# A change to a kernel

A Trainium2 kernel in Tile for eight cores. Each change is traced through the code before it is run; then its result is given, and at the end why.

## The inputs

From the reference program:

~~~python
kernel_name = 'mk_perceiver_d1_seqx_r2_0d6eca'
~~~

The reference program's inputs, by name, type and shape, before any split over the cores:

~~~text
x: bfloat16 [1, 256, 512]
ctx_1024: bfloat16 [1, 25088, 512]
L0_xattn_Wq: bfloat16 [512, 512]
L0_xattn_bq: bfloat16 [512]
L0_xattn_Wk: bfloat16 [512, 512]
L0_xattn_bk: bfloat16 [512]
L0_xattn_Wv: bfloat16 [512, 512]
L0_xattn_bv: bfloat16 [512]
L0_attn_w_in: bfloat16 [1536, 512]
L0_attn_kernel_offsets: bfloat16 [16, 16]
L0_attn_kernel_amplitudes: bfloat16 [16, 16]
L0_attn_kernel_sharpness: bfloat16 [16, 16]
L0_ffn_Wg: bfloat16 [512, 8]
L0_ffn_W1: bfloat16 [8, 512, 1024]
L0_ffn_W2: bfloat16 [8, 512, 1024]
L0_ffn_W3: bfloat16 [8, 1024, 512]
~~~

## The kernel

This version passes the check below. Parts that the changes do not touch are left out, as marked.

~~~python
from contextlib import ExitStack
import ml_dtypes
import numpy as np
import concourse.bass as bass
from concourse import mybir
BF = mybir.dt.bfloat16
F32 = mybir.dt.float32
ACT = mybir.ActivationFunctionType
ALU = mybir.AluOpType
AX = mybir.AxisListType
GROUPS = [list(range(8))]
EPS = 1e-5
NTILE = 49
SIZES = [1, 2, 2, 2] + [4] * 10 + [2]
MACROS = [(sum(SIZES[:i]), n) for i, n in enumerate(SIZES)]
def input_shard_spec():
    every = ("core_a", "core_b", "hbm")
    return {
        "ctx_1024": (None, "core_a", None),
        "L0_xattn_Wq": ("core_b", None),
        "L0_xattn_bq": ("core_b",),
        "L0_xattn_Wk": ("core_b", None),
# ... lines 23 to 48 left out
def kernel(tc, ins, outs):
    E = mybir.EngineType
    with tc.manual_schedule(engines={E.PE, E.DVE, E.Activation, E.SP, E.Pool}):
        _kernel(tc, ins, outs)
def _kernel(tc, ins, outs):
# ... lines 54 to 63 left out
    with ExitStack() as es:
        const = es.enter_context(tc.sbuf_pool(name="const", bufs=1))
        dram = es.enter_context(tc.tile_pool(name="dram", bufs=1, space=bass.MemoryType.DRAM))
        work = es.enter_context(tc.sbuf_pool(name="work", bufs=1))
# ... lines 68 to 70 left out
        def load_ctx(m):
            t0, nt = MACROS[m]
            ct = ct_pool.tile([128, 16, 128], BF, name="ct")
            for a in range(4):
                src = ctx[t0 * 128 : (t0 + nt) * 128, bass.ds(par, 1), a, :]
                nc.sync.dma_start(
                    out=ct[32 * a : 32 * a + 32, 0 : 4 * nt],
                    in_=src.rearrange("(t i) o d -> i (t o) d", i=32),
                )
            return ct
        cts = {}
        wk_n = const.tile([128, 2, 512], BF, name="wk_n")
        wv_n = const.tile([128, 2, 512], BF, name="wv_n")
        wq_n = const.tile([128, 2, 512], BF, name="wq_n")
        cbf = const.tile([128, 272], BF, name="cbf")
        xq = const.tile([128, 512], BF, name="xq")
        bq = const.tile([128, 2], BF, name="bq")
        def load_w(eng, dst, name):
            eng.dma_start(out=dst[:], in_=ins[name].rearrange("(t p) d -> p t d", p=128))
# ... lines 90 to 92 left out
        par = nc.sync.snap(nc.sync.partition_id() % 2)
        pid_g = nc.gpsimd.partition_id()
        rows = ins["ctx_1024"][0].rearrange("(n two) d -> n two d", two=2)
        def load_rows(m):
            t0, nt = MACROS[m]
            ct = ct_pool.tile([128, 4, 512], BF, name="ct")
            nc.sync.dma_start(
                out=ct[:, 0:nt],
                in_=rows[t0 * 128 : (t0 + nt) * 128, bass.ds(par, 1), :].rearrange("(t p) o d -> p (t o) d", p=128),
            )
            return ct
        cts[0] = load_rows(0)
        cts[1] = load_rows(1)
        load_w(nc.scalar, wv_n, "L0_xattn_Wv")
        cts[2] = load_rows(2)
        nc.sync.dma_start(out=xq[:], in_=xpar[:, bass.ds(par, 1), :].rearrange("n o d -> n (o d)"))
        load_w(nc.sync, wq_n, "L0_xattn_Wq")
        cts[3] = load_rows(3)
        cts[4] = load_ctx(4)
        cts[5] = load_ctx(5)
        with nc.allow_non_contiguous_dma(reason="256 bias values"):
            nc.sync.dma_start(out=bq[:], in_=ins["L0_xattn_bq"].rearrange("(f p) -> p f", p=128))
        ident = cbf[:, 0:128]
        flip = cbf[:, 128:256]
        sel_y = cbf[:, 256:272]
        zero = work.tile([128, 512], BF, name="zero")
        nc.vector.memset(zero[:], 0.0)
        tiny = work.tile([128, 1], F32, name="tiny")
        nc.scalar.activation(tiny[:], zero[:, 0:1], ACT.Exp)
        nhalf = const.tile([128, 1], F32, name="nhalf")
        ones = const.tile([128, 1], BF, name="ones")
        nc.gpsimd.memset(ones[:], 1.0)
        nc.gpsimd.memset(nhalf[:], -0.5)
        KT = const.tile([128, 2, NTILE * 128], BF, name="KT")
        V = const.tile([128, NTILE, 4, 65], BF, name="V")
        V2 = work.tile([128, 2, 2, 33], BF, name="V2")
        w1 = const.tile([128, 4, 1024], BF, name="w1")
        w2 = const.tile([128, 4, 1024], BF, name="w2")
        w3 = const.tile([128, 8, 512], BF, name="w3")
        xo = const.tile([128, 2, 512], BF, name="xo")
        bvb = const.tile([128, 512], BF, name="bvb")
        win_n = const.tile([128, 3, 2, 128], BF, name="win_n")
        tis = const.tile([32, 3], BF, name="tis")
        wg = const.tile([128, 4, 8], BF, name="wg")
        selx = const.tile([128, 16], BF, name="selx")
        hmask = const.tile([32, 2], F32, name="hmask")
        onehot = const.tile([128, 8], F32, name="onehot")
        xb = work.tile([128, 2, 512], F32, name="xb")
        rel = work.tile([32, 3, 256], F32, name="rel")
        tisf = work.tile([32, 3], F32, name="tisf")
        sq = rel[:].rearrange("p a b -> p (a b)")
        def misc_loads():
            nc.gpsimd.dma_start(out=cbf[:, 128:272], in_=bf_dram[:, 128:272])
            with nc.allow_non_contiguous_dma(reason="96 kernel values"):
                for i, k in enumerate(("offsets", "amplitudes", "sharpness")):
                    nc.gpsimd.dma_start(
                        out=tis[:, i : i + 1],
                        in_=ins[f"L0_attn_kernel_{k}"].rearrange("h (k o) -> (h k) o", o=1),
                    )
            nc.gpsimd.dma_start(out=wg[:], in_=ins["L0_ffn_Wg"].rearrange("(p c) e -> p c e", c=4))
            nc.gpsimd.dma_start(out=hmask[:], in_=mask_dram[:, :])
            nc.gpsimd.dma_start(out=selx[:], in_=selx_dram[bass.ds(pid_g, 1)].rearrange("o p f -> (o p) f"))
            nc.gpsimd.iota(
                rel[:],
                pattern=[[-1, 3], [-2, 256]],
                base=255,
                channel_multiplier=0,
                allow_small_or_imprecise_dtypes=True,
            )
            nc.gpsimd.dma_start(out=xo[:], in_=x[0].rearrange("(n two) d -> n two d", two=2))
            nc.gpsimd.dma_start(
                out=bvb[:], in_=ins["L0_xattn_bv"].rearrange("(o d) -> o d", o=1).to_broadcast([128, 512])
            )
            nc.gpsimd.dma_start(out=onehot[:], in_=eye_dram[bass.ds(pid_g, 1), :].to_broadcast([128, 8]))
            wi_view = w_in.rearrange("(g r t i) (a d) -> a g r i t d", g=3, r=8, t=2, a=4)
            for a in range(4):
                for g in range(3):
                    nc.gpsimd.dma_start(
                        out=win_n[32 * a : 32 * a + 32, g],
                        in_=wi_view[a, g, bass.ds(pid_g, 1)].rearrange("o i t d -> (o i) t d"),
                    )
            nc.gpsimd.tensor_copy(tisf[:], tis[:])
            nc.gpsimd.tensor_scalar(sq, sq, tisf[:, 0:1], None, ALU.subtract)
            nc.gpsimd.tensor_tensor(sq, sq, sq, ALU.mult)
            for p in range(2):
                nc.gpsimd.tensor_tensor(xb[:, p], xo[:, p], bvb[:], ALU.add)
        def layernorm_stats(src, tag):
            stats = work.tile([128, 6], F32, name=f"st_{tag}")
            nc.vector.bn_stats(out=stats[:], in_=src)
            mv = work.tile([128, 2], F32, name=f"mv_{tag}")
            nc.vector.bn_aggr(out=mv[:], in_=stats[:])
            rstd = work.tile([128, 1], F32, name=f"rs_{tag}")
            nc.vector.tensor_scalar(mv[:, 1:2], mv[:, 1:2], EPS, None, ALU.add)
            nc.gpsimd.tensor_tensor(rstd[:], mv[:, 1:2], nhalf[:], ALU.pow)
            return mv, rstd
        O_sb = work.tile([128, 260], BF, name="O_sb")
        wiT = work.tile([128, 4, 192], BF, name="wiT")
        Bt = work.tile([128, 2, 2, 3, 128], BF, name="Bt")
        nsh = work.tile([32, 1], F32, name="nsh")
        amp = work.tile([32, 2], F32, name="amp")
        ex = work.tile([32, 768], F32, name="ex")
        bhl = work.tile([2, 2, 768], BF, name="bhl")
        qT = work.tile([128, 2, 128], BF, name="qT")
        with ps1:
# ... lines 197 to 200 left out
            O = o_ps.tile([128, 260], F32, name="O")
            wkT = work.tile([128, 4, 256], BF, name="wkT")
            wvT = work.tile([128, 4, 256], BF, name="wvT")
            wqT = work.tile([128, 4, 256], BF, name="wqT")
            def copy(eng, dst, src):
                (eng.copy if eng is nc.scalar else eng.tensor_copy)(dst, src)
            def w_T(dst, src, eng):
                ps = kv_ps.tile([128, 4, 256], BF, name="kv")
                for c in range(4):
                    for f in range(2):
                        nc.tensor.transpose(ps[:, c, f * 128 : (f + 1) * 128], src[:, f, c::4], ident)
                copy(eng, dst[:], ps[:])
            def transpose_ctx(m):
                t0, nt = MACROS[m]
                cT = cT_pool.tile([128, 4, 512], BF, name="cT")
                nc.vector.transpose(
                    cT[:, :, 0 : nt * 128].rearrange("p c (t i) -> p c t i", i=32),
                    cts[m][:, 0 : 4 * nt].rearrange("p t (j c) -> p c t j", c=4),
                )
                return cT
            def transpose_rows(m, eng):
                t0, nt = MACROS[m]
                cT = cT_pool.tile([128, 4, 512], BF, name="cT")
                ps = kv_ps.tile([128, 4, 256], BF, name="kv")
                for t in range(nt):
                    for c in range(4):
                        nc.tensor.transpose(ps[:, c, t * 128 : (t + 1) * 128], cts[m][:, t, c::4], ident)
                copy(eng, cT[:, :, 0 : nt * 128], ps[:, :, 0 : nt * 128])
                return cT
            def project_k(m, f, eng):
                t0, nt = MACROS[m]
                n = nt * 128
                ps = kv_ps.tile([128, 512], F32, name="kv")
                for c in range(4):
                    nc.tensor.matmul(
                        ps[:, 0:n],
                        wkT[:, c, f * 128 : (f + 1) * 128],
                        cTs[m][:, c, 0:n],
                        start=(c == 0),
                        stop=(c == 3),
                    )
                copy(eng, KT[:, f, t0 * 128 : t0 * 128 + n], ps[:, 0:n])
            def project_v(m, j, eng):
                t0, nt = MACROS[m]
                k = min(2, nt - j)
                ps = kv_ps.tile([128, 512], F32, name="kv")
# ... lines 247 to 260 left out
            def scores(t0, k):
                s = s_ps.tile([128, 2, 512], F32, name="s")
                for i in range(k):
                    for f in range(2):
                        o = (i * 2 + f) * 128
                        tok = (t0 + i) * 128
                        for e in range(2):
                            r = slice(64 * e, 64 * e + 64)
                            nc.tensor.matmul(
                                s[:, e, o : o + 128], KT[r, f, tok : tok + 128], qT[r, f, :], start=True, stop=True
                            )
                pt = p_pool.tile([128, 2, 512], BF, name="pt")
                nc.scalar.activation(pt[:, :, 0 : k * 256], s[:, :, 0 : k * 256], ACT.Exp)
                return [(t0 + i, pt, i) for i in range(k)]
            def attend(tiles):
                for t, pt, i in tiles:
                    for h in range(4):
                        f, e = h // 2, h % 2
                        o = (i * 2 + f) * 128
                        nc.tensor.matmul(
                            O[:, h * 65 : (h + 1) * 65],
                            pt[:, e, o : o + 128],
                            V[:, t, h, :],
                            start=(t == 0 and h == 0),
                            stop=(t == NTILE - 1),
                            skip_group_check=True,
                        )
            warm = s_ps.tile([128, 2, 512], F32, name="s")
            def keep_warm(n):
                for i in range(n):
                    nc.tensor.matmul(warm[:, i % 2, :], zero[:, 0:128], zero[:], start=True, stop=True)
            act_e, dve = nc.scalar, nc.vector
            cTs = {}
            bq8 = work.tile([128, 2], F32, name="bq8")
            xqn = work.tile([128, 512], BF, name="xqn")
            xT = work.tile([128, 4, 128], BF, name="xT")
            to_score = [MACROS[m] for m in range(4)]
            to_attend = []
            def step(n=2):
                while to_attend:
                    attend(to_attend.pop(0))
                for _ in range(n):
                    if to_score:
                        to_attend.append(scores(*to_score.pop(0)))
            keep_warm(5)
            w_T(wkT, wk_n, dve)
            cTs[0] = transpose_rows(0, act_e)
            for f in range(2):
                project_k(0, f, act_e)
            cTs[1] = transpose_rows(1, dve)
            w_T(wvT, wv_n, act_e)
            for f in range(2):
                project_k(1, f, dve)
            mv, rstd = layernorm_stats(xq[:], "q")
            nc.gpsimd.memset(V[:, :, :, 64:65], 1.0)
            nc.gpsimd.memset(V2[:, :, :, 32:33], 1.0)
            nc.gpsimd.tensor_scalar(bq8[:], bq[:], 0.125, None, ALU.mult)
            misc_loads()
            cTs[2] = transpose_rows(2, dve)
            project_v(0, 0, act_e)
            project_v(1, 0, act_e)
            nc.vector.tensor_scalar(xqn[:], xq[:], mv[:, 0:1], rstd[:], ALU.subtract, ALU.mult)
            w_T(wqT, wq_n, act_e)
            for f in range(2):
                project_k(2, f, dve)
            xT_ps = kv_ps.tile([128, 4, 128], BF, name="kv")
# ... lines 327 to 332 left out
            for f in range(2):
                q_ps = kv_ps.tile([128, 512], F32, name="kv")
# ... lines 335 to 342 left out
                nc.scalar.activation(
                    qT[:, f, :], q_ps[:, 0:128], ACT.Identity, bias=bq8[:, f : f + 1], scale=0.125
                )
            for f in range(2):
# ... lines 347 to 350 left out
            for m in range(4, last - 1):
# ... lines 352 to 375 left out
                if m == 10:
                    for i in range(2):
                        bp = kv_ps.tile([128, 512], F32, name="kv")
# ... lines 379 to 384 left out
                    bscr = dram.tile([2, 2, 3, 256], BF, name="bscr")
# ... lines 386 to 396 left out
            step()
            to_score.append((t0, 2))
            project_v(m, 0, dve)
            project_v(m, 2, dve)
            step()
            for f in range(2):
                project_k(last, f, dve)
            to_score.append((t0 + 2, 2))
            step()
            final = scores(*MACROS[last])
# ... lines 407 to 420 left out
        def bank(shape, dtype, b, name):
            return ps.tile(shape, dtype, name=name, offset=2048 * b)
        recvO = work.tile([128, 8, 260], BF, name="recvO")
        with tc.collective(replica_groups=GROUPS, shared_outs=[recvO[:]], sems=1) as cc:
            (s,) = cc.sems
            inc = cc.remote_dma_broadcast_einops(recvO[:], O_sb[:], remote_sem=s, repeat="R p f -> S p R f")
            cc.wait_inc(s, inc, acquire=[recvO[:]])
        def dummy(n, b, rhs):
            w = bank([128, 512], F32, b, f"warm{b}")
            for i in range(n):
                nc.tensor.matmul(w[:], zero[:, 0:128], rhs, start=True, stop=True)
        dummy(8, 5, zero[:])
        x1 = late.tile([128, 2, 512], F32, name="x1")
        ls = work.tile([128, 4, 4], F32, name="ls")
        def transpose_xn(XT, xn, p, b, eng, tag):
            t_ps = bank([128, 4, 128], BF, b, f"t_ps_{tag}{p}")
            for c in range(4):
                nc.tensor.transpose(t_ps[:, c, :], xn[:, p, c::4], ident)
            copy_to(eng, XT[:, :, 128 * p : 128 * p + 128], t_ps[:])
        def copy_to(eng, dst, src):
            (eng.copy if eng is nc.scalar else eng.tensor_copy)(dst, src)
        def normalise(eng, dst, src, mv, rstd, tag):
            if eng is nc.scalar:
                nmr = work.tile([128, 1], F32, name=f"nmr_{tag}")
                nc.gpsimd.tensor_scalar(nmr[:], mv[:, 0:1], rstd[:], -1.0, ALU.mult, ALU.mult)
                eng.activation(dst, src, ACT.Identity, bias=nmr[:], scale=rstd[:])
            else:
                eng.tensor_scalar(dst, src, mv[:, 0:1], rstd[:], ALU.subtract, ALU.mult)
        bad = const.tile([1, 1], mybir.dt.int32, name="bad")
        def check_sums():
            ok = work.tile([128, 2, 16], F32, name="ok")
            okb = work.tile([128, 16], BF, name="okb")
            lsf = ls[:].rearrange("q a b -> q (a b)")
            nc.vector.tensor_scalar(ok[:, 0], lsf, 1e-20, None, ALU.is_ge)
            nc.vector.tensor_scalar(ok[:, 1], lsf, 1e25, None, ALU.is_le)
            nc.vector.tensor_tensor(okb[:], ok[:, 0], ok[:, 1], ALU.mult)
            n_ps = bank([1, 16], F32, 7, "n_ps")
            nc.tensor.matmul(n_ps[:], ones[:], okb[:], start=True, stop=True)
            cnt = work.tile([1, 1], F32, name="cnt")
            nc.vector.tensor_reduce(cnt[:], n_ps[:], AX.X, ALU.add)
            nc.vector.tensor_scalar(bad[:], cnt[:], 2047.5, None, ALU.is_lt)
        def shifted_attention():
            chunks = [(t, min(4, NTILE - t)) for t in range(0, NTILE, 4)]
            mc = late.tile([128, 4, len(chunks)], F32, name="mc")
            m4 = late.tile([128, 4], F32, name="m4")
            n4 = late.tile([128, 4], F32, name="n4")
            send = late.tile([128, 264], F32, name="send")
            recv = late.tile([128, 8, 264], F32, name="recv")
            def chunk_scores(h, i):
                t, k = chunks[i]
                r = slice(64 * (h % 2), 64 * (h % 2) + 64)
                sp = bank([128, 512], F32, i % 2, "slow_s")
                nc.tensor.matmul(
                    sp[:, 0 : 128 * k],
                    qT[r, h // 2, :],
                    KT[r, h // 2, 128 * t : 128 * (t + k)],
                    start=True,
                    stop=True,
                )
                return sp
            for h in range(4):
                for i, (t, k) in enumerate(chunks):
                    sp = chunk_scores(h, i)
                    nc.vector.tensor_reduce(mc[:, h, i : i + 1], sp[:, 0 : 128 * k], AX.X, ALU.max)
            nc.vector.tensor_reduce(m4[:], mc[:], AX.X, ALU.max)
            nc.vector.tensor_scalar(n4[:], m4[:], -1.0, None, ALU.mult)
            o_ps = bank([128, 4, 65], F32, 4, "slow_o")
            for h in range(4):
                for i, (t, k) in enumerate(chunks):
                    sp = chunk_scores(h, i)
                    pe = hg_sb.tile([128, 512], BF, name="pe")
                    nc.scalar.activation(pe[:, 0 : 128 * k], sp[:, 0 : 128 * k], ACT.Exp, bias=n4[:, h : h + 1])
                    tp = bank([128, 4, 128], BF, 2 + i % 2, "slow_t")
                    for j in range(k):
                        nc.tensor.transpose(tp[:, j, :], pe[:, 128 * j : 128 * j + 128], ident)
                    pT = hg_sb.tile([128, 4, 128], BF, name="pT")
                    nc.vector.tensor_copy(pT[:, 0:k], tp[:, 0:k])
                    for j in range(k):
                        nc.tensor.matmul(
# ... lines 500 to 503 left out
                            stop=(t + j == NTILE - 1),
                            skip_group_check=True,
                        )
            nc.vector.tensor_copy(send[:, 0:260].rearrange("p (h d) -> p h d", h=4), o_ps[:])
# ... lines 508 to 515 left out
            w = late.tile([128, 2, 4, 4], F32, name="w")
            top = late.tile([128, 4, 4], F32, name="wtop")
            den = late.tile([128, 4, 4], F32, name="wden")
            tmp = late.tile([128, 4, 64], F32, name="wtmp")
            nc.vector.tensor_tensor(top[:], mx[0], mx[1], ALU.max)
            for a in range(2):
                nc.vector.tensor_tensor(w[:, a], mx[a], top[:], ALU.subtract)
            nc.scalar.activation(w[:], w[:], ACT.Exp)
            nc.vector.tensor_tensor(den[:], w[:, 0], part[0][:, :, :, 64], ALU.mult)
            nc.vector.tensor_tensor(top[:], w[:, 1], part[1][:, :, :, 64], ALU.mult)
            nc.vector.tensor_tensor(den[:], den[:], top[:], ALU.add)
            nc.vector.reciprocal(den[:], den[:])
            for a in range(2):
                nc.vector.tensor_tensor(w[:, a], w[:, a], den[:], ALU.mult)
            for p in range(2):
                for g in range(2):
                    xv = x1[:, p, 256 * g : 256 * g + 256].rearrange("q (h d) -> q h d", h=4)
                    nc.vector.tensor_copy(xv, xb[:, p, 256 * g : 256 * g + 256].rearrange("q (h d) -> q h d", h=4))
                    for a in range(2):
                        wv = w[:, a, 2 * g + p].rearrange("q (h o) -> q h o", o=1).to_broadcast([128, 4, 64])
                        nc.vector.tensor_tensor(tmp[:], part[a][:, 2 * g + p, :, 0:64], wv, ALU.mult)
                        nc.vector.tensor_tensor(xv, xv, tmp[:], ALU.add)
        def layers(fast):
            if fast:
                os_ps = [bank([128, 2, 256], F32, p, f"os_ps{p}") for p in range(2)]
                for p in range(2):
                    for g in range(2):
                        for a in range(2):
                            nc.tensor.matmul(
                                os_ps[p][:, g, :],
                                ident,
                                recvO[:, 4 * a + 2 * g + p, 0:256],
                                start=(g == 0 and a == 0),
                                stop=(a == 1),
                                skip_group_check=True,
                            )
            L = [bank([128, 2, 256], F32, 3 + h, f"L{h}") for h in range(2)]
            for h in range(2):
                for l in range(2):
                    for p in range(2):
                        nc.tensor.matmul(
                            L[h][:, p, :],
                            flip,
                            Bt[:, l, h, 1 - p : 3 - p, :],
                            start=(l == 0 and p == 0),
                            stop=False,
                            skip_group_check=True,
                        )
            if fast:
                rl = work.tile([128, 4, 4], F32, name="rl")
                nc.vector.tensor_tensor(ls[:], recvO[:, 0:4, 256:260], recvO[:, 4:8, 256:260], ALU.add)
                nc.vector.reciprocal(rl[:], ls[:])
                rlv = rl[:].rearrange("q (g p) h -> q p g h", p=2)
                for g in range(2):
                    for h in range(4):
                        nc.scalar.activation(
                            x1[:, 1, 256 * g + 64 * h : 256 * g + 64 * h + 64],
                            os_ps[1][:, g, 64 * h : 64 * h + 64],
                            ACT.Identity,
                            scale=rlv[:, 1, g, h : h + 1],
                        )
                for g in range(2):
                    for h in range(4):
                        c = slice(256 * g + 64 * h, 256 * g + 64 * h + 64)
                        nc.vector.scalar_tensor_tensor(
                            x1[:, 0, c],
                            os_ps[0][:, g, 64 * h : 64 * h + 64],
                            rlv[:, 0, g, h : h + 1],
                            xb[:, 0, c],
                            ALU.mult,
                            ALU.add,
                        )
            XT = late.tile([128, 4, 256], BF, name="XT")
            xn = late.tile([128, 2, 512], BF, name="xn")
            mv0, rstd0 = layernorm_stats(x1[:, 0], "a0")
            if fast:
                nc.vector.tensor_tensor(x1[:, 1], x1[:, 1], xb[:, 1], ALU.add)
            normalise(nc.scalar, xn[:, 0], x1[:, 0], mv0, rstd0, "a0")
            mv1, rstd1 = layernorm_stats(x1[:, 1], "a1")
            normalise(nc.vector, xn[:, 1], x1[:, 1], mv1, rstd1, "a1")
            transpose_xn(XT, xn, 0, 2, nc.scalar, "a")
            transpose_xn(XT, xn, 1, 7, nc.vector, "a")
            ao = work.tile([128, 2, 64], BF, name="ao")
            qk_ps = bank([64, 2, 256], F32, 5, "qk_ps")
            v_ps = bank([128, 2, 64], F32, 6, "v_ps")
            qk = late.tile([64, 2, 256], BF, name="qk")
            for i, g in enumerate((2, 0)):
                for c in range(4):
                    nc.tensor.matmul(
                        qk_ps[:, i, :], wiT[:, c, 64 * g : 64 * g + 64], XT[:, c, :], start=(c == 0), stop=(c == 3)
                    )
            nc.scalar.mul(qk[:, 0, :], qk_ps[:, 0, :], float(1.0 / np.sqrt(32.0)))
            nc.vector.tensor_copy(qk[:, 1, :], qk_ps[:, 1, :])
            for t in range(2):
                for c in range(4):
                    nc.tensor.matmul(
                        v_ps[:, t, :],
                        XT[:, c, 128 * t : 128 * t + 128],
                        wiT[:, c, 64:128],
                        start=(c == 0),
                        stop=(c == 3),
                    )
            for p in range(2):
                for h in range(2):
                    r = slice(32 * h, 32 * h + 32)
                    nc.tensor.matmul(
                        L[h][:, p, :],
                        qk[r, 0, 128 * p : 128 * p + 128],
                        qk[r, 1, :],
                        start=False,
                        stop=True,
                        skip_group_check=True,
                    )
            nm = work.tile([128, 2, 2], F32, name="nm")
            P2 = late.tile([128, 2, 2, 256], BF, name="P2")
            PT = late.tile([128, 2, 2, 2, 128], BF, name="PT")
            ra = work.tile([128, 2, 2, 1], F32, name="ra")
            recvA = work.tile([128, 2, 8, 64], BF, name="recvA")
            for p in range(2):
                for h in range(2):
                    nc.vector.tensor_reduce(nm[:, p, h : h + 1], L[h][:, p, :], AX.X, ALU.max, negate=True)
                    nc.scalar.activation(P2[:, p, h, :], L[h][:, p, :], ACT.Exp, bias=nm[:, p, h : h + 1])
            nc.vector.tensor_copy(V2[:, :, :, 0:32], v_ps[:].rearrange("p t (h d) -> p t h d", h=2))
            with tc.collective(replica_groups=GROUPS, shared_outs=[recvA[:]], sems=2) as cc:
                for p in range(2):
                    PT_ps = bank([128, 2, 2, 128], BF, p, f"PT_ps{p}")
                    for h in range(2):
                        for t in range(2):
                            nc.tensor.transpose(PT_ps[:, h, t, :], P2[:, p, h, 128 * t : 128 * t + 128], ident)
                    nc.vector.tensor_copy(PT[:, p], PT_ps[:])
                    a_ps = bank([128, 2, 33], F32, 2 if p == 0 else 7, f"a_ps{p}")
                    for h in range(2):
                        for t in range(2):
                            nc.tensor.matmul(a_ps[:, h, :], PT[:, p, h, t, :], V2[:, t, h, :], start=(t == 0), stop=(t == 1))
                    nc.vector.reciprocal(ra[:, p], a_ps[:, :, 32:33])
                    nc.vector.tensor_tensor(
                        ao[:, p].rearrange("q (h d) -> q h d", h=2),
                        a_ps[:, :, 0:32],
                        ra[:, p].to_broadcast([128, 2, 32]),
                        ALU.mult,
                    )
                    inc = cc.remote_dma_broadcast_einops(
                        recvA[:, p], ao[:, p], remote_sem=cc.sems[p], repeat="R p f -> S p R f"
                    )
                for p in range(2):
                    cc.wait_inc(cc.sems[p], inc, acquire=[recvA[:, p]])
            if fast:
                dummy(8, 5, zero[:])
            x2 = late.tile([128, 2, 512], F32, name="x2")
            XT2 = late.tile([128, 4, 256], BF, name="XT2")
            xn2 = late.tile([128, 2, 512], BF, name="xn2")
            x2h = late.tile([128, 2, 512], BF, name="x2h")
            x2l = late.tile([128, 2, 512], BF, name="x2l")
            yb = late.tile([128, 2, 512], BF, name="yb")
            act = late.tile([128, 2, 8, 128], BF, name="act")
            recv3 = work.tile([128, 2, 512], BF, name="recv3")
            fin = work.tile([16, 2, 512], BF, name="fin")
            fall = work.tile([16, 2, 8, 512], BF, name="fall")
            def residual(p, eng):
                eng.tensor_tensor(
                    x2[:, p].rearrange("q (r f) -> q r f", r=8),
                    x1[:, p].rearrange("q (r f) -> q r f", r=8),
                    recvA[:, p],
                    ALU.add,
                )
            def halves(p):
                nc.gpsimd.tensor_copy(x2h[:, p], x2[:, p])
                nc.gpsimd.tensor_tensor(x2l[:, p], x2[:, p], x2h[:, p], ALU.subtract)
            lgs = []
            def gate(p):
                if p == 0:
                    lgs.append(bank([128, 2, 8], F32, 6, "lg_ps"))
                lg_ps = lgs[0][:, p, :]
                for c in range(4):
                    nc.tensor.matmul(
                        lg_ps, XT2[:, c, 128 * p : 128 * p + 128], wg[:, c, :], start=(c == 0), stop=(c == 3)
                    )
                g = work.tile([128, 32], F32, name=f"gate{p}")
                top, own8, own, dd, de = g[:, 0:8], g[:, 8:16], g[:, 16:17], g[:, 18:20], g[:, 20:22]
                nc.vector.max(top, lg_ps)
                nc.vector.tensor_tensor(own8, lg_ps, onehot[:], ALU.mult)
                nc.vector.tensor_reduce(own, own8, AX.X, ALU.add)
                nc.vector.tensor_scalar(dd[:, 1:2], top[:, 1:2], top[:, 0:1], None, ALU.subtract)
                nc.vector.tensor_scalar(dd[:, 0:1], own, top[:, 0:1], None, ALU.subtract)
                nc.scalar.activation(de, dd, ACT.Exp)
                den, msk, cmb = g[:, 22:23], g[:, 24:25], g[:, 26:27]
                nc.vector.tensor_tensor(msk, own, top[:, 1:2], ALU.is_ge)
                nc.vector.tensor_scalar(den, de[:, 1:2], 1.0, None, ALU.add)
                nc.vector.scalar_tensor_tensor(msk, msk, 0.5, de[:, 0:1], ALU.mult, ALU.mult)
                nc.vector.reciprocal(den, den)
                nc.vector.tensor_tensor(cmb, msk, den, ALU.mult)
                return cmb
            def hidden(p, k):
                hg = bank([128, 2, 2, 128], F32, k, f"hg{p}{k}")
                for i, w in enumerate((w1, w2)):
                    for jj in range(2):
                        j = 2 * k + jj
                        for c in range(4):
                            nc.tensor.matmul(
                                hg[:, i, jj, :],
                                w[:, c, 128 * j : 128 * j + 128],
                                XT2[:, c, 128 * p : 128 * p + 128],
                                start=(c == 0),
                                stop=(c == 3),
                            )
                sl = hg_sb.tile([128, 2, 128], F32, name="sl")
                nc.scalar.activation(sl[:], hg[:, 0], ACT.Tanh, scale=0.5)
                s2 = hg_sb.tile([128, 2, 128], F32, name="s2")
                nc.vector.scalar_tensor_tensor(s2[:], sl[:], 1.0, hg[:, 0], ALU.add, ALU.mult)
                nc.vector.tensor_tensor(act[:, p, 2 * k : 2 * k + 2, :], s2[:], hg[:, 1], ALU.mult)
            def experts_out(p, cmb):
                y_ps = bank([128, 512], F32, 4 + p, f"y_ps{p}")
                for j in range(8):
                    nc.tensor.matmul(y_ps[:], act[:, p, j, :], w3[:, j, :], start=(j == 0), stop=(j == 7))
                nc.vector.tensor_scalar(yb[:, p, :], y_ps[:], cmb, None, ALU.mult)
            def reduce_y(p):
                with tc.collective(replica_groups=GROUPS, shared_outs=[recv3[:, p]], sems=1) as cc:
                    inc = cc.remote_dma_broadcast_einops(
                        recv3[:, p], yb[:, p], remote_sem=cc.sems[0], rearrange="R (S q) f -> S (R q) f"
                    )
                    cc.wait_inc(cc.sems[0], inc, acquire=[recv3[:, p]])
            def residual_own(p):
                f_ps = bank([16, 512], F32, 7 if p == 0 else 0, f"f_ps{p}")
                for i, v in enumerate((x2h, x2l)):
                    nc.tensor.matmul(f_ps[:], selx[:], v[:, p, :], start=(i == 0), stop=False)
                return f_ps
            def finish(p, f_ps, eng):
                nc.tensor.matmul(f_ps[:], sel_y, recv3[:, p, :], start=False, stop=True)
                copy_to(eng, fin[:, p], f_ps[:])
                with tc.collective(replica_groups=GROUPS, shared_outs=[fall[:, p]], sems=1) as cc:
                    inc = cc.remote_dma_broadcast_einops(
                        fall[:, p], fin[:, p], remote_sem=cc.sems[0], repeat="R p f -> S p R f"
                    )
                    cc.wait_inc(cc.sems[0], inc, acquire=[fall[:, p]])
                ov = out[0].rearrange("(r q two) d -> two q r d", r=8, two=2)
                nc.sync.dma_start(out=ov[p], in_=fall[:, p])
            residual(0, nc.vector)
            mv0, rstd0 = layernorm_stats(x2[:, 0], "f0")
            normalise(nc.vector, xn2[:, 0], x2[:, 0], mv0, rstd0, "f0")
            transpose_xn(XT2, xn2, 0, 6, nc.scalar, "f")
            residual(1, nc.gpsimd)
            mv1, rstd1 = layernorm_stats(x2[:, 1], "f1")
            normalise(nc.scalar, xn2[:, 1], x2[:, 1], mv1, rstd1, "f1")
            for p in range(2):
                halves(p)
            if fast:
                check_sums()
            hidden(0, 0)
            hidden(0, 1)
            transpose_xn(XT2, xn2, 1, 5, nc.scalar, "f")
            cmb0 = gate(0)
            hidden(0, 2)
            hidden(0, 3)
            cmb1 = gate(1)
            hidden(1, 0)
            experts_out(0, cmb0)
            f0 = residual_own(0)
            reduce_y(0)
            hidden(1, 1)
            hidden(1, 2)
            finish(0, f0, nc.scalar)
            hidden(1, 3)
            experts_out(1, cmb1)
            f1 = residual_own(1)
            reduce_y(1)
            flag = None
            if fast:
                flag = nc.values_load(bad[0:1, 0:1], min_val=0, max_val=1)
            finish(1, f1, nc.vector)
            return flag
        flag = layers(True)
        with tc.If(flag > 0):
            shifted_attention()
            layers(False)
~~~

## The check

Each version is built for the chip and then run in the instruction-level simulator with its race detector on. The run must end, and the outputs must be finite and agree with the reference within bounds. A version can fail by a data race, a semaphore race, a deadlock, NaN or inf, wrong values, a read of memory that it has not written, or a refusal by the build. The simulator fills memory that was never written with NaN and refuses most reads of bytes that still belong to an earlier tile. Tile gives a tile its slot at its first write; tiles of one tag take their slots in the order in which the code first writes them, while other ready work may be reordered; a deadlock over slots is found when the kernel is built.

## Change 1, to the kernel above

~~~diff
--- before.py
+++ after.py
@@ -120,6 +120,8 @@
         tiny = work.tile([128, 1], F32, name="tiny")
         nc.scalar.activation(tiny[:], zero[:, 0:1], ACT.Exp)
         nhalf = const.tile([128, 1], F32, name="nhalf")
+        shift = const.tile([128, 1], F32, name="shift")
+        nc.gpsimd.memset(shift[:], -30.0)
         ones = const.tile([128, 1], BF, name="ones")
         nc.gpsimd.memset(ones[:], 1.0)
         nc.gpsimd.memset(nhalf[:], -0.5)
@@ -176,15 +178,21 @@
             nc.gpsimd.tensor_tensor(sq, sq, sq, ALU.mult)
             for p in range(2):
                 nc.gpsimd.tensor_tensor(xb[:, p], xo[:, p], bvb[:], ALU.add)
-        def layernorm_stats(src, tag):
-            stats = work.tile([128, 6], F32, name=f"st_{tag}")
-            nc.vector.bn_stats(out=stats[:], in_=src)
-            mv = work.tile([128, 2], F32, name=f"mv_{tag}")
-            nc.vector.bn_aggr(out=mv[:], in_=stats[:])
-            rstd = work.tile([128, 1], F32, name=f"rs_{tag}")
-            nc.vector.tensor_scalar(mv[:, 1:2], mv[:, 1:2], EPS, None, ALU.add)
-            nc.gpsimd.tensor_tensor(rstd[:], mv[:, 1:2], nhalf[:], ALU.pow)
-            return mv, rstd
+        def layernorm_stats(srcs):
+            res = []
+            raw = []
+            for src, tag in srcs:
+                stats = work.tile([128, 6], F32, name=f"st_{tag}")
+                nc.vector.bn_stats(out=stats[:], in_=src)
+                raw.append(stats)
+            for stats, (src, tag) in zip(raw, srcs):
+                mv = work.tile([128, 2], F32, name=f"mv_{tag}")
+                nc.vector.bn_aggr(out=mv[:], in_=stats[:])
+                rstd = work.tile([128, 1], F32, name=f"rs_{tag}")
+                nc.vector.tensor_scalar(mv[:, 1:2], mv[:, 1:2], EPS, None, ALU.add)
+                nc.gpsimd.tensor_tensor(rstd[:], mv[:, 1:2], nhalf[:], ALU.pow)
+                res.append((mv, rstd))
+            return res
         O_sb = work.tile([128, 260], BF, name="O_sb")
         wiT = work.tile([128, 4, 192], BF, name="wiT")
         Bt = work.tile([128, 2, 2, 3, 128], BF, name="Bt")
@@ -270,7 +278,7 @@
                                 s[:, e, o : o + 128], KT[r, f, tok : tok + 128], qT[r, f, :], start=True, stop=True
                             )
                 pt = p_pool.tile([128, 2, 512], BF, name="pt")
-                nc.scalar.activation(pt[:, :, 0 : k * 256], s[:, :, 0 : k * 256], ACT.Exp)
+                nc.scalar.activation(pt[:, :, 0 : k * 256], s[:, :, 0 : k * 256], ACT.Exp, bias=shift[:])
                 return [(t0 + i, pt, i) for i in range(k)]
             def attend(tiles):
                 for t, pt, i in tiles:
@@ -311,7 +319,7 @@
             w_T(wvT, wv_n, act_e)
             for f in range(2):
                 project_k(1, f, dve)
-            mv, rstd = layernorm_stats(xq[:], "q")
+            ((mv, rstd),) = layernorm_stats([(xq[:], "q")])
             nc.gpsimd.memset(V[:, :, :, 64:65], 1.0)
             nc.gpsimd.memset(V2[:, :, :, 32:33], 1.0)
             nc.gpsimd.tensor_scalar(bq8[:], bq[:], 0.125, None, ALU.mult)
@@ -451,8 +459,8 @@
             ok = work.tile([128, 2, 16], F32, name="ok")
             okb = work.tile([128, 16], BF, name="okb")
             lsf = ls[:].rearrange("q a b -> q (a b)")
-            nc.vector.tensor_scalar(ok[:, 0], lsf, 1e-20, None, ALU.is_ge)
-            nc.vector.tensor_scalar(ok[:, 1], lsf, 1e25, None, ALU.is_le)
+            nc.vector.tensor_scalar(ok[:, 0], lsf, 1e-28, None, ALU.is_ge)
+            nc.vector.tensor_scalar(ok[:, 1], lsf, 1e30, None, ALU.is_le)
             nc.vector.tensor_tensor(okb[:], ok[:, 0], ok[:, 1], ALU.mult)
             n_ps = bank([1, 16], F32, 7, "n_ps")
             nc.tensor.matmul(n_ps[:], ones[:], okb[:], start=True, stop=True)
@@ -538,7 +546,7 @@
         def layers(fast):
             if fast:
                 os_ps = [bank([128, 2, 256], F32, p, f"os_ps{p}") for p in range(2)]
-                for p in range(2):
+                for p in (1, 0):
                     for g in range(2):
                         for a in range(2):
                             nc.tensor.matmul(
@@ -549,18 +557,20 @@
                                 stop=(a == 1),
                                 skip_group_check=True,
                             )
-            L = [bank([128, 2, 256], F32, 3 + h, f"L{h}") for h in range(2)]
-            for h in range(2):
-                for l in range(2):
-                    for p in range(2):
+            L = [bank([128, 2, 256], F32, 3 + p, f"L{p}") for p in range(2)]
+            for p in range(2):
+                for h in range(2):
+                    for l in range(2):
                         nc.tensor.matmul(
-                            L[h][:, p, :],
+                            L[p][:, h, :],
                             flip,
                             Bt[:, l, h, 1 - p : 3 - p, :],
-                            start=(l == 0 and p == 0),
+                            start=(l == 0 and h == 0),
                             stop=False,
                             skip_group_check=True,
                         )
+            if fast:
+                dummy(12, 6, zero[:])
             if fast:
                 rl = work.tile([128, 4, 4], F32, name="rl")
                 nc.vector.tensor_tensor(ls[:], recvO[:, 0:4, 256:260], recvO[:, 4:8, 256:260], ALU.add)
@@ -574,25 +584,19 @@
                             ACT.Identity,
                             scale=rlv[:, 1, g, h : h + 1],
                         )
-                for g in range(2):
-                    for h in range(4):
-                        c = slice(256 * g + 64 * h, 256 * g + 64 * h + 64)
-                        nc.vector.scalar_tensor_tensor(
-                            x1[:, 0, c],
-                            os_ps[0][:, g, 64 * h : 64 * h + 64],
-                            rlv[:, 0, g, h : h + 1],
-                            xb[:, 0, c],
-                            ALU.mult,
-                            ALU.add,
-                        )
+                nc.vector.tensor_tensor(
+                    x1[:, 0].rearrange("q (g h d) -> q g h d", g=2, h=4),
+                    os_ps[0][:].rearrange("q g (h d) -> q g h d", h=4),
+                    rlv[:, 0].rearrange("q g (h o) -> q g h o", o=1).to_broadcast([128, 2, 4, 64]),
+                    ALU.mult,
+                )
+                for p in range(2):
+                    nc.vector.tensor_tensor(x1[:, p], x1[:, p], xb[:, p], ALU.add)
             XT = late.tile([128, 4, 256], BF, name="XT")
             xn = late.tile([128, 2, 512], BF, name="xn")
-            mv0, rstd0 = layernorm_stats(x1[:, 0], "a0")
-            if fast:
-                nc.vector.tensor_tensor(x1[:, 1], x1[:, 1], xb[:, 1], ALU.add)
-            normalise(nc.scalar, xn[:, 0], x1[:, 0], mv0, rstd0, "a0")
-            mv1, rstd1 = layernorm_stats(x1[:, 1], "a1")
-            normalise(nc.vector, xn[:, 1], x1[:, 1], mv1, rstd1, "a1")
+            st = layernorm_stats([(x1[:, p], f"a{p}") for p in range(2)])
+            normalise(nc.scalar, xn[:, 0], x1[:, 0], *st[0], "a0")
+            normalise(nc.vector, xn[:, 1], x1[:, 1], *st[1], "a1")
             transpose_xn(XT, xn, 0, 2, nc.scalar, "a")
             transpose_xn(XT, xn, 1, 7, nc.vector, "a")
             ao = work.tile([128, 2, 64], BF, name="ao")
@@ -615,11 +619,12 @@
                         start=(c == 0),
                         stop=(c == 3),
                     )
+            nc.vector.tensor_copy(V2[:, :, :, 0:32], v_ps[:].rearrange("p t (h d) -> p t h d", h=2))
             for p in range(2):
                 for h in range(2):
                     r = slice(32 * h, 32 * h + 32)
                     nc.tensor.matmul(
-                        L[h][:, p, :],
+                        L[p][:, h, :],
                         qk[r, 0, 128 * p : 128 * p + 128],
                         qk[r, 1, :],
                         start=False,
@@ -633,16 +638,17 @@
             recvA = work.tile([128, 2, 8, 64], BF, name="recvA")
             for p in range(2):
                 for h in range(2):
-                    nc.vector.tensor_reduce(nm[:, p, h : h + 1], L[h][:, p, :], AX.X, ALU.max, negate=True)
-                    nc.scalar.activation(P2[:, p, h, :], L[h][:, p, :], ACT.Exp, bias=nm[:, p, h : h + 1])
-            nc.vector.tensor_copy(V2[:, :, :, 0:32], v_ps[:].rearrange("p t (h d) -> p t h d", h=2))
+                    nc.vector.tensor_reduce(nm[:, p, h : h + 1], L[p][:, h, :], AX.X, ALU.max, negate=True)
+                    nc.scalar.activation(P2[:, p, h, :], L[p][:, h, :], ACT.Exp, bias=nm[:, p, h : h + 1])
+            if fast:
+                dummy(4, 6, zero[:])
             with tc.collective(replica_groups=GROUPS, shared_outs=[recvA[:]], sems=2) as cc:
                 for p in range(2):
                     PT_ps = bank([128, 2, 2, 128], BF, p, f"PT_ps{p}")
                     for h in range(2):
                         for t in range(2):
                             nc.tensor.transpose(PT_ps[:, h, t, :], P2[:, p, h, 128 * t : 128 * t + 128], ident)
-                    nc.vector.tensor_copy(PT[:, p], PT_ps[:])
+                    copy_to(nc.vector if p == 0 else nc.scalar, PT[:, p], PT_ps[:])
                     a_ps = bank([128, 2, 33], F32, 2 if p == 0 else 7, f"a_ps{p}")
                     for h in range(2):
                         for t in range(2):
@@ -660,7 +666,7 @@
                 for p in range(2):
                     cc.wait_inc(cc.sems[p], inc, acquire=[recvA[:, p]])
             if fast:
-                dummy(8, 5, zero[:])
+                dummy(15, 5, zero[:])
             x2 = late.tile([128, 2, 512], F32, name="x2")
             XT2 = late.tile([128, 4, 256], BF, name="XT2")
             xn2 = late.tile([128, 2, 512], BF, name="xn2")
@@ -750,16 +756,14 @@
                 ov = out[0].rearrange("(r q two) d -> two q r d", r=8, two=2)
                 nc.sync.dma_start(out=ov[p], in_=fall[:, p])
             residual(0, nc.vector)
-            mv0, rstd0 = layernorm_stats(x2[:, 0], "f0")
+            ((mv0, rstd0),) = layernorm_stats([(x2[:, 0], "f0")])
             normalise(nc.vector, xn2[:, 0], x2[:, 0], mv0, rstd0, "f0")
             transpose_xn(XT2, xn2, 0, 6, nc.scalar, "f")
             residual(1, nc.gpsimd)
-            mv1, rstd1 = layernorm_stats(x2[:, 1], "f1")
+            ((mv1, rstd1),) = layernorm_stats([(x2[:, 1], "f1")])
             normalise(nc.scalar, xn2[:, 1], x2[:, 1], mv1, rstd1, "f1")
             for p in range(2):
                 halves(p)
-            if fast:
-                check_sums()
             hidden(0, 0)
             hidden(0, 1)
             transpose_xn(XT2, xn2, 1, 5, nc.scalar, "f")
@@ -768,6 +772,8 @@
             hidden(0, 3)
             cmb1 = gate(1)
             hidden(1, 0)
+            if fast:
+                check_sums()
             experts_out(0, cmb0)
             f0 = residual_own(0)
             reduce_y(0)
~~~

### Trace

**Step 1. Hunks in order.**
- `shift`: new [128,1] F32 tile in `const`, memset on GpSimd to -30.0.
- `layernorm_stats`: takes a list and issues every `bn_stats` before any `bn_aggr`. Four call sites are adapted.
- `scores`: the Exp takes `bias=shift[:]`.
- `check_sums`: bounds become 1e-28 and 1e30, and the call moves behind `hidden(1, 0)` (PSUM bank 7, `bad`).
- `os_ps` matmuls: the p order is reversed (banks 0 and 1).
- `L`: indexed by p instead of h; banks 3 and 4; the inner index is now h.
- `dummy(12, 6, ...)` and `dummy(4, 6, ...)` added on bank 6; `dummy(8, 5)` becomes `dummy(15, 5)`.
- x1: eight `scalar_tensor_tensor` become one broadcast multiply plus two adds of `xb`.
- The V2 copy moves ahead of the q·k matmuls.
- The PT copy for p = 1 goes to ScalarE.

**Step 2. `shift` and the Exp.** Is the bias written under its name before the first read? `nc.gpsimd.memset(shift[:], -30.0)` precedes `scores` in the code, the tile is tracked, and a [128,1] F32 SBUF bias is a legal pointer operand. The numbers: exp(-30) is about 9.4e-14, so a sum over 6272 tokens with scores near zero is about 6e-10. bf16 and F32 both hold that. The ratio of O to its sum is unchanged by the factor, because columns 256:260 of `recvO` carry the same one (the packing itself is in left-out lines). 6e-10 lies inside [1e-28, 1e30]. This one closes.

**Step 3. `layernorm_stats`.** With two sources, `st_a0` and `st_a1` are separately named tiles, as are `mv_*` and `rs_*`. `zip(raw, srcs)` pairs each stats tile with its tag. The single-source calls unpack `((mv, rstd),)` from a list of one pair. `*st[0]` gives `mv, rstd` in `normalise`'s order. The results are the same as before.

**Step 4. x1.** `rlv` is "q p g h"; `rlv[:, 0]` is [128,2,4], broadcast to [128,2,4,64]. `os_ps[0]` is [128,2,256], viewed as [128,2,4,64]. Each operand has three free dimensions, and only `os_ps[0]` is in PSUM, so the Trainium skill's limit of one PSUM tensor input to a VectorE instruction holds. Is `xb` added twice to p = 1? The old add under `if fast` is deleted, and the new loop adds it once for each p, inside the `if fast` block. On the slow path `shifted_attention` adds it. Reversing p for `os_ps` changes no start flag, since each p has its own bank.

**Step 5. L bias matmuls.** `L[p]` is [128,2,256] F32, 2048 bytes, one bank: p=0 in bank 3, p=1 in bank 4. Trips for p=0: (h0,l0) has start=True, clears the bank's bits and writes columns 0:256; (h0,l1) adds; (h1,l0) has start=False, finds clear bits in columns 256:512 and overwrites; (h1,l1) adds. For p=1 the same in bank 4. The rhs `Bt[:, l, h, 1-p:3-p, :]` has 256 columns. The accumulation flags are right, and `flip` is a full K=128 operand, so one row position only.

**Step 6. The q·k matmuls into L.** The lines are `r = slice(32 * h, 32 * h + 32)`, then `L[p][:, h, :]`, `qk[r, 0, 128 * p : ...]`, `qk[r, 1, :]`. Trips:
- p=0, h=0: K=32 at SBUF partitions 0:32, row tile 0, output bank 3, columns 0:256, partitions 0:128.
- p=0, h=1: K=32 at partitions 32:64, row tile 32, output bank 3, columns 256:512, partitions 0:128.
- p=1, h=0: row tile 0, bank 4. p=1, h=1: row tile 32, bank 4.

Do two row tiles now write one bank at once? Before the change the target was `L[h]`, so row tile 0 wrote only bank 3 and row tile 32 only bank 4. Now trips 1 and 2 are back to back on TensorE, share bank 3 and all four quadrants, and differ in row tile.

The Trainium skill's PSUM page says different row tiles cannot access the same bank at the same time, that software must synchronise them, and that two TensorE writes from different row tiles of one tiling mode into one bank × quadrant raise a collision at 4 or more fp32 columns; here there are 256. Its TensorE page says matmuls at different row groups run concurrently, starting about 4 ns apart, so queue order does not separate them. 

Does anything else order them? Between two TensorE instructions Tile gives queue order only, which suffices except across row tiles; two live tiles never share a bank, but here both heads are in one tile. No other engine's instruction stands between trip 1 and trip 2, and neither reads the other's result. Disjoint columns do not help, since the conflict goes by bank × quadrant. The same holds for trips 3 and 4 in bank 4. This is followed to a failure: an unordered pair of writes to one PSUM bank.

**Step 7. Does the passing code contain the same pair elsewhere?** In `scores`, `r` is 64*e and the output is `s[:, e, ...]`; a [128,2,512] F32 tile puts e=0 and e=1 in different banks. So there each row tile has its own bank, unlike the new L.

**Step 8. Dummies and V2.** `dummy(12, 6)` precedes `v_ps` and nothing reads its values; the later `v_ps` matmuls use start=True. `dummy(4, 6)` needs bank 6 after `v_ps`: its only reader, the V2 copy, now stands before it, so the release precedes the overwrite. `dummy(15, 5)` follows `qk_ps`'s two readers, `nc.scalar.mul` and `tensor_copy`. `lg_ps` and `t_ps_f0` come later on bank 6. V2's ones column is untouched.

**Step 9. PT copy and `check_sums`.** ScalarE may read bf16 from PSUM and write SBUF; bank 1 is separate from bank 0, and the transposes before it and the matmuls after it are tracked through `PT`. `n_ps` in bank 7 now comes after `a_ps1`'s readers and before `f_ps0`; its reader `tensor_reduce` is issued before `residual_own(0)`, so the bank changes hands in order. `bad` is written before `nc.values_load` behind `reduce_y(1)`. Both close.

**Step 10. Weighing.** One fault stands: `L[p][:, h, :]` puts row tiles 0 and 32 into one bank with nothing between the matmuls. It is present on every schedule, since the two are adjacent in the TensorE queue, and is met in `layers(True)`. The values would be right if the writes were ordered, so the expected report is a PSUM bank conflict rather than wrong numbers. The forecast is a data race.

Verdict before the run: it fails with a data race (chance of passing: 8 in 100).

### Result

The version failed with a data race.

~~~text
concourse.bass_interp.WorkerRaceCondition: Worker process crashed during simulation: 1 (exit code 1), 2 (exit code 1), 3 (exit code 1), 4 (exit code 1), 5 (exit code 1), 6 (exit code 1), 7 (exit code 1), 8 (exit code 1)
Worker 1 raised bass_rust.PsumBankConflict: PSUM bank conflict (core 0): PE WRITE(L0_1357) and the earlier PE WRITE(L0_1357) both use PSUM bank 3, partitions 0-31, and nothing orders them: the earlier instruction is PE instruction #1678 and engine PE is only synchronized with PE instructions through #1660. PSUM collision: two Tensor Engine matmuls from different row tiles (stationary operands at SBUF partitions 0 and 32, tiling mode 32x128) write the same PSUM bank quadrant (partitions 0-127 and 0-127) without ordering. The PE array runs different row tiles of one tiling mode concurrently; on  [cut]
Prior Instruction I-1449 :  PE Matmult wait:S[DVE_88]>=72 out=[dt.float32@L0_1357_set:[[512, 128], [1, 256]]] in=[dt.bfloat16@qk_1429_set+256:[[512, 32], [1, 256]], dt.bfloat16@qk_1429_set:[[512, 32], [1, 128]]] start_tensor_calc=False stop_tensor_calc=True tile_size=(32, 128) tile_position=(0, 0) ldweights=False  layer=timed_kernel
Current Instruction I-1450 :  PE Matmult out=[dt.float32@L0_1357_set+256:[[512, 128], [1, 256]]] in=[dt.bfloat16@qk_1429_set+16640:[[512, 32], [1, 256]], dt.bfloat16@qk_1429_set+16384:[[512, 32], [1, 128]]] start_tensor_calc=False stop_tensor_calc=True tile_size=(32, 128) tile_position=(32, 0) ldweights=False  update:S[PE_88]+=2 layer=timed_kernel
Prior Instruction Traceback:
File "kernel.py", line 52, in kernel
_kernel(tc, ins, outs)
File "kernel.py", line 792, in _kernel
flag = layers(True)
File "kernel.py", line 626, in layers
nc.tensor.matmul(
~~~

## Trying a fix

Step 6 found this fault. PE instructions I-1449 and I-1450 are its trips for p=0: tile positions (0, 0) and (32, 0), both writing L0_1357 in bank 3. A repair must give each head's row tile its own bank, hence `L[h][:, p, :]` at all printed uses.

~~~diff
--- before.py
+++ after.py
@@ -558,13 +558,13 @@
                                 skip_group_check=True,
                             )
-            L = [bank([128, 2, 256], F32, 3 + p, f"L{p}") for p in range(2)]
+            L = [bank([128, 2, 256], F32, 3 + h, f"L{h}") for h in range(2)]
             for p in range(2):
                 for h in range(2):
                     for l in range(2):
                         nc.tensor.matmul(
-                            L[p][:, h, :],
+                            L[h][:, p, :],
                             flip,
                             Bt[:, l, h, 1 - p : 3 - p, :],
-                            start=(l == 0 and h == 0),
+                            start=(l == 0 and p == 0),
                             stop=False,
                             skip_group_check=True,
@@ -625,5 +625,5 @@
                     r = slice(32 * h, 32 * h + 32)
                     nc.tensor.matmul(
-                        L[p][:, h, :],
+                        L[h][:, p, :],
                         qk[r, 0, 128 * p : 128 * p + 128],
                         qk[r, 1, :],
@@ -639,6 +639,6 @@
             for p in range(2):
                 for h in range(2):
-                    nc.vector.tensor_reduce(nm[:, p, h : h + 1], L[p][:, h, :], AX.X, ALU.max, negate=True)
-                    nc.scalar.activation(P2[:, p, h, :], L[p][:, h, :], ACT.Exp, bias=nm[:, p, h : h + 1])
+                    nc.vector.tensor_reduce(nm[:, p, h : h + 1], L[h][:, p, :], AX.X, ALU.max, negate=True)
+                    nc.scalar.activation(P2[:, p, h, :], L[h][:, p, :], ACT.Exp, bias=nm[:, p, h : h + 1])
             if fast:
                 dummy(4, 6, zero[:])
~~~

Row tile 0 then writes only bank 3 and row tile 32 only bank 4. The changed loop order stays: each bank's first matmul is p=0, l=0 with start, and p=1 finds clear bits in columns 256:512. Banks and sizes are unchanged. The remaining risk is a second fault behind the stop: the moved `check_sums`, the ScalarE copy of PT or the dummies on bank 6. These trace clean, so a pass is expected. Chance of passing: 90 in 100.

The patched version passed the check.

The run confirms that one bank per head removes the bank conflict and shows no second fault; the patched version was not run on a chip. It cures the fault, but gives up the grouping by p: both p of a head share a bank again. Keeping it with a bank for each pair of p and head would take four logits banks, and `qk_ps` and `v_ps` hold 5 and 6. "A repair must give each head's row tile its own bank" is too strong: ordering the writes would do too.

## Why change 1 failed

The deciding rule comes from the message and from the Trainium skill's PSUM page: different row tiles may not access one bank at the same time, and software must order them. Before the change `L[h]` gave each row tile its own bank. The fault is real on a chip too: the skill measured error 1004 for such writes at four or more fp32 columns.

The trace in hindsight. Step 6 decided it, and step 7 rightly found that `scores` keeps its row tiles in separate banks.

Step 9 names the wrong tile for half of its copy: the transposes before it are tracked through `PT_ps`, which they write and the copy reads. Only the matmuls after it are tracked through `PT`. Its conclusion stands.

Step 2 rested partly on left-out packing lines and on the guess of "scores near zero". It also compared one core's sum with the bounds, while `ls` adds two slices of `recvO`; on its own guess that makes about 1.2e-9, which lies inside them too. The patched version keeps the shift and the new bounds and passed, but its result does not say how large the sums were or which value `flag` took.

To carry over. When a change regroups PSUM tiles by another loop index, list for each bank the SBUF start partitions of the matmul operands that write it; two row tiles of one tiling mode in one bank × quadrant need an ordering between them, whatever their columns.
